# A change to a kernel

A Trainium2 kernel in Tile for eight cores. Each change is traced through the code before it is run; then its result is given, and at the end why.

## The inputs

From the reference program:

~~~python
kernel_name = 'mk_metaformer_d2_conv_nchw256_r4_5c0ffc'
~~~

The reference program's inputs, by name, type and shape, before any split over the cores:

~~~text
x: bfloat16 [4, 64, 56, 56]
L0_conv_conv1_w: bfloat16 [16, 64]
L0_conv_bn_gamma: bfloat16 [16]
L0_conv_bn_beta: bfloat16 [16]
L0_conv_bn_mean: bfloat16 [16]
L0_conv_bn_var: bfloat16 [16]
L0_conv_conv2_w: bfloat16 [196, 16]
L0_conv_conv2_b: bfloat16 [196]
L0_ffn_gate_w: bfloat16 [64, 16]
L0_ffn_gate_b: bfloat16 [16]
L0_ffn_w1: bfloat16 [16, 64, 128]
L0_ffn_w2: bfloat16 [16, 64, 128]
L0_ffn_w3: bfloat16 [16, 128, 64]
L1_conv_S1s: bfloat16 [48, 64, 3, 3]
L1_conv_S2s: bfloat16 [6, 72, 64]
L1_conv_U1s: bfloat16 [6, 8, 64]
L1_conv_U2s: bfloat16 [432, 64, 3, 3]
L1_conv_bias: bfloat16 [64]
L1_ffn_U_i: bfloat16 [64, 64]
L1_ffn_V_i: bfloat16 [64, 64]
L1_ffn_b_i: bfloat16 [64]
L1_ffn_U_f: bfloat16 [64, 64]
L1_ffn_V_f: bfloat16 [64, 64]
L1_ffn_b_f: bfloat16 [64]
L1_ffn_U_c: bfloat16 [64, 64]
L1_ffn_V_c: bfloat16 [64, 64]
L1_ffn_b_c: bfloat16 [64]
L1_ffn_U_o: bfloat16 [64, 64]
L1_ffn_V_o: bfloat16 [64, 64]
L1_ffn_b_o: bfloat16 [64]
~~~

## The kernel

This version passes the check below.

~~~python
import numpy as np
from concourse import bass, mybir
from concourse.masks import make_identity
BF = mybir.dt.bfloat16
F32 = mybir.dt.float32
H16 = mybir.dt.float16
F32R = mybir.dt.float32r
AF = mybir.ActivationFunctionType
OP = mybir.AluOpType
AX = mybir.AxisListType
W = 49
L = 7
NCH = 56
FR = 17
IR = 23
CR = 15
RC = [(0, 9), (9, 8)]
def input_shard_spec():
    return {"x": (("core_a", "core_b"), None, None, None)}
class _Ctx:
    pass
def _layernorm(k, src, parts):
    nc, ps, sb = k.nc, k.ps, k.sb
    for lo, n, dst, eps in parts:
        xc = ps.tile([128, 512], F32, tag="ps", name="xc")
        nc.tensor.matmul(xc[:, :n], lhsT=k.cen[:], rhs=src(lo, n), start=True, stop=True)
        sq = sb.tile([128, 512], F32R, tag="sq", name="sq")
        nc.scalar.activation(sq[:, :n], xc[:, :n], AF.Square)
        var = ps.tile([128, 512], F32, tag="ps", name="var")
        nc.tensor.matmul(var[:, :n], lhsT=k.avg32[:], rhs=sq[:, :n], start=True, stop=True)
        ve = sb.tile([128, 512], F32, tag="ve", name="ve")
        nc.scalar.activation(ve[:, :n], var[:, :n], AF.Identity, bias=eps[:])
        rstd = sb.tile([128, 512], F32, tag="rstd", name="rstd")
        nc.gpsimd.tensor_tensor(rstd[:, :n], ve[:, :n], k.mh[:].to_broadcast([128, n]), OP.pow)
        a, b = xc[:, :n], rstd[:, :n]
        if len(dst.shape) == 3:
            a = a.rearrange("p (r c) -> p r c", c=56)
            b = b.rearrange("p (r c) -> p r c", c=56)
        nc.vector.tensor_tensor(dst, a, b, OP.mult)
def _plan(units, dve0=0.0, act0=0.0, pool0=0.0):
    d, a, p = dve0, act0, pool0
    res = []
    for n, can2x, act_pre in units:
        a += act_pre
        opts = [(d + (120 + n) / 0.96, "D")]
        ea = a + 60 + n / 1.1
        if can2x:
            opts.append((max(d, ea) + (58 + n / 2) / 0.96, "V"))
        opts.append((max(p, ea) + 2.04 * n, "P"))
        t, w = min(opts)
        if w == "D":
            d = t
        else:
            a = ea
            if w == "V":
                d += (58 + n / 2) / 0.96
            else:
                p = t
        res.append(w)
    return res
def kernel(tc, ins, outs):
    nc = tc.nc
    out = outs[0]
    k = _Ctx()
    k.nc = nc
    with (
        tc.sbuf_pool(name="const", bufs=1) as cp,
        tc.sbuf_pool(name="work", bufs=3) as sb,
    ):
        k.sb = sb
        pid = nc.sync.partition_id()
        half = nc.sync.snap(pid % 2)
        x3b = cp.tile([128, CR * 56], F32, name="x3")
        tn = cp.tile([128, CR * 56], H16, name="tn")
        x3 = x3b
        mask = cp.tile([128, 2], F32, name="mask")
        UU = cp.tile([128, 3, 128], BF, name="UU")
        VV = cp.tile([128, 3, 128], BF, name="VV")
        BB = cp.tile([3, 128], BF, name="BB")
        sel = cp.tile([3, 3 * NCH], BF, name="sel")
        with tc.psum_pool(name="ps", bufs=6) as ps, tc.psum_pool(name="acc", bufs=2) as pacc:
            k.ps = ps
            _front(tc, k, ins, cp, sb, ps, pacc, half, mask, UU, VV, BB, sel, x3, tn)
        _recurrence(tc, k, out, cp, sb, mask, UU, VV, BB, sel, x3, tn)
def _front(tc, k, ins, cp, sb, ps, pacc, half, mask, UU, VV, BB, sel, x3, tn):
    nc = k.nc
    xin = cp.tile([128, IR, 56], BF, name="xin")
    x = ins["x"]
    nc.sync.dma_start(out=xin[0:64, 5:23, :], in_=x[0, :, bass.ds(half * 28, 18), :])
    nc.sync.dma_start(out=xin[64:128, 0:19, :], in_=x[0, :, bass.ds(half * 28 + 9, 19), :])
    nc.sync.dma_start(out=xin[0:64, 0:5, :], in_=x[0, :, bass.ds(half * 23, 5), :])
    nc.sync.dma_start(out=xin[64:128, 19:23, :], in_=x[0, :, bass.ds(half * 24 + 28, 4), :])
    w2n = cp.tile([98, 2, 16], BF, name="w2n")
    nc.scalar.dma_start(out=w2n[:], in_=ins["L0_conv_conv2_w"][:, :].rearrange("(t r) j -> r t j", t=2))
    c1n = cp.tile([16, 128], BF, name="c1n")
    for g in range(2):
        nc.scalar.dma_start(out=c1n[:, g * 64:g * 64 + 64], in_=ins["L0_conv_conv1_w"][:, :])
    b2n = cp.tile([98, 2], BF, name="b2n")
    with nc.allow_non_contiguous_dma(reason="small weights"):
        nc.scalar.dma_start(out=b2n[:], in_=ins["L0_conv_conv2_b"][:].rearrange("(t r) -> r t", t=2))
    bn = cp.tile([16, 4], BF, name="bn")
    for i, nm in enumerate(("gamma", "beta", "mean", "var")):
        nc.gpsimd.dma_start(out=bn[:, i:i + 1], in_=ins["L0_conv_bn_" + nm][:].rearrange("(p o) -> p o", o=1))
    mk = np.ones((2, 128, 2), np.float32)
    mk[0, :64, 0] = 0.0
    mk[1, 64:, 1] = 0.0
    masktab = nc.inline_tensor(mk.reshape(2, 256), name="masktab")
    nc.sync.dma_start(out=mask[:], in_=masktab[bass.ds(half, 1), :].rearrange("o (p t) -> (o p) t", t=2))
    ident = cp.tile([128, 128], BF, name="ident")
    make_identity(nc, ident[:])
    avg = cp.tile([128, 128], BF, name="avg")
    nc.vector.memset(avg[:], 0.0)
    nc.vector.memset(avg[0:64, 0:64], 1.0 / 64)
    nc.vector.memset(avg[64:128, 64:128], 1.0 / 64)
    k.cen = cp.tile([128, 128], BF, name="cen")
    nc.vector.tensor_tensor(k.cen[:], ident[:], avg[:], OP.subtract)
    k.avg32 = cp.tile([128, 128], F32R, name="avg32")
    nc.vector.tensor_copy(k.avg32[:], avg[:])
    k.mh = cp.tile([128, 1], F32, name="mh")
    nc.vector.memset(k.mh[:], -0.5)
    eps6 = cp.tile([128, 1], F32, name="eps6")
    nc.vector.memset(eps6[:], 1e-6)
    eps5 = cp.tile([128, 1], F32, name="eps5")
    nc.vector.memset(eps5[:], 1e-5)
    warm = cp.tile([128, 1], F32, name="warm")
    nc.scalar.activation(warm[:], eps5[:], AF.Silu)
    xn = cp.tile([128, IR, 62], H16, name="xn")
    nc.vector.memset(xn[:, :, 0:3], 0.0)
    nc.vector.memset(xn[:, :, 59:62], 0.0)
    idh = cp.tile([128, 128], H16, name="idh")
    nc.vector.tensor_copy(idh[:], ident[:])
    s17 = cp.tile([32, 128], F32, name="s17")
    nc.vector.memset(s17[:], 0.0)
    for q in range(4):
        nc.vector.tensor_copy(s17[:, q * 32:q * 32 + 16], ident[0:32, 0:16])
    for c in (48, 112):
        nc.vector.tensor_copy(s17[:, c:c + 1], ident[0:32, 16:17])
    w1lhs = cp.tile([128, 128], BF, name="w1lhs")
    nc.vector.memset(w1lhs[:], 0.0)
    tp = ps.tile([128, 512], F32, tag="ps", name="tp")
    nc.tensor.matmul(tp[:, 0:16], lhsT=c1n[:], rhs=ident[0:16, 0:16], start=True, stop=True)
    for g in range(2):
        pp = slice(64 * g, 64 * g + 64)
        for q in (g, g + 2):
            nc.vector.tensor_copy(w1lhs[pp, q * 32:q * 32 + 16], tp[pp, 0:16])
    w2r = cp.tile([98, 2, 2, 128], BF, name="w2r")
    nc.gpsimd.memset(w2r[:], 0.0)
    for h in range(2):
        for q in (h, h + 2):
            nc.gpsimd.tensor_copy(w2r[:, :, h, q * 32:q * 32 + 16], w2n[:])
        for c in (48, 112):
            nc.gpsimd.tensor_copy(w2r[:, :, h, c:c + 1], b2n[:].unsqueeze(2))
    w2t = cp.tile([128, 2, 196], BF, name="w2t")
    for h in range(2):
        tp = ps.tile([128, 512], F32, tag="ps", name="tp")
        for t in range(2):
            nc.tensor.matmul(tp[:, t * 98:(t + 1) * 98], lhsT=w2r[:, t, h, :], rhs=ident[0:98, 0:98], start=True, stop=True)
        nc.scalar.activation(w2t[:, h, :], tp[:, 0:196], AF.Copy)
    w2full = cp.tile([128, 49, 128], BF, name="w2full")
    w2v = w2t[:].rearrange("p h (g t) -> p t (h g)", g=4)
    for eng, t0, t1 in ((nc.vector, 0, 8), (nc.scalar, 8, 24), (nc.gpsimd, 24, 37), (nc.vector, 37, 49)):
        o = w2full[:, t0:t1, :].rearrange("p t (q c) -> p t q c", c=16)
        i = w2v[:, t0:t1, :].unsqueeze(3).to_broadcast([128, t1 - t0, 8, 16])
        if eng is nc.scalar:
            eng.activation(o, i, AF.Copy)
        else:
            eng.tensor_copy(o, i)
    bnp = cp.tile([32, 2], F32, name="bnp")
    nc.vector.memset(bnp[:, 0:1], 0.0)
    nc.vector.memset(bnp[:, 1:2], 1.0)
    bnf = cp.tile([16, 4], F32, name="bnf")
    nc.vector.tensor_copy(bnf[:], bn[:])
    nc.vector.tensor_scalar(bnp[0:16, 0:1], bnf[:, 3:4], 1e-5, None, OP.add)
    nc.gpsimd.tensor_tensor(bnp[0:16, 0:1], bnp[0:16, 0:1], k.mh[0:16], OP.pow)
    nc.vector.tensor_tensor(bnp[0:16, 0:1], bnp[0:16, 0:1], bnf[:, 0:1], OP.mult)
    nc.vector.tensor_tensor(bnp[0:16, 1:2], bnp[0:16, 0:1], bnf[:, 2:3], OP.mult)
    nc.vector.tensor_tensor(bnp[0:16, 1:2], bnf[:, 1:2], bnp[0:16, 1:2], OP.subtract)
    tp = ps.tile([128, 512], F32, tag="ps", name="tp")
    nc.tensor.matmul(tp[:, 0:2], lhsT=s17[:], rhs=bnp[:], start=True, stop=True)
    bns = cp.tile([128, 2], F32, name="bns")
    nc.vector.tensor_copy(bns[:], tp[:, 0:2])
    chunks = [(0, 8), (8, 8), (16, 7)]
    _layernorm(
        k, lambda lo, n: xin[:, lo // 56:(lo + n) // 56, :].rearrange("p r c -> p (r c)"),
        [(a * 56, n * 56, xn[:, a:a + n, 3:59], eps6) for a, n in chunks],
    )
    nc.vector.tensor_scalar(xn[:, 0:5, :], xn[:, 0:5, :], mask[:, 0:1], None, OP.mult)
    nc.vector.tensor_scalar(xn[:, 19:23, :], xn[:, 19:23, :], mask[:, 1:2], None, OP.mult)
    rr = cp.tile([128, FR, 56], H16, name="rr")
    accs = [pacc.tile([128, 512], F32, tag="acc", name=f"acc{i}") for i in range(2)]
    for r0, nr in RC:
        p1 = ps.tile([128, 512], F32, tag="ps", name="p1")
        nc.tensor.matmul(p1[:, :nr * 56], lhsT=w1lhs[:], rhs=xn[:, r0 + 3:r0 + 3 + nr, 3:59], start=True, stop=True)
        nc.scalar.activation(
            rr[:, r0:r0 + nr, :].rearrange("p r c -> p (r c)"), p1[:, :nr * 56], AF.Relu,
            bias=bns[:, 1:2], scale=bns[:, 0:1],
        )
    gw = cp.tile([128, 32], BF, name="gw")
    nc.gpsimd.memset(gw[:], 0.0)
    W1 = cp.tile([128, 16, 128], BF, name="W1")
    W2 = cp.tile([128, 16, 128], BF, name="W2")
    for p0 in (0, 64):
        nc.sync.dma_start(out=gw[p0:p0 + 64, p0 // 4:p0 // 4 + 16], in_=ins["L0_ffn_gate_w"][:, :])
        nc.sync.dma_start(out=W1[p0:p0 + 64], in_=ins["L0_ffn_w1"][:, :, :].rearrange("e d h -> d e h"))
        nc.sync.dma_start(out=W2[p0:p0 + 64], in_=ins["L0_ffn_w2"][:, :, :].rearrange("e d h -> d e h"))
    W3 = cp.tile([128, 16, 64], BF, name="W3")
    nc.sync.dma_start(out=W3[:], in_=ins["L0_ffn_w3"][:, :, :].rearrange("e h o -> h e o"))
    gb = cp.tile([119, 16], BF, name="gb")
    nc.sync.dma_start(out=gb[:], in_=ins["L0_ffn_gate_b"][:].rearrange("(o e) -> o e", o=1).to_broadcast([119, 16]))
    u2 = cp.tile([108, 4, 576], BF, name="u2")
    nc.sync.dma_start(out=u2[:], in_=ins["L1_conv_U2s"][:, :, :, :].rearrange("(q r) c a b -> r q (c a b)", q=4))
    s1 = cp.tile([48, 576], BF, name="s1")
    nc.sync.dma_start(out=s1[:], in_=ins["L1_conv_S1s"][:, :, :, :].rearrange("r c a b -> r (c a b)"))
    s2 = cp.tile([108, 4, 64], BF, name="s2")
    nc.sync.dma_start(out=s2[:], in_=ins["L1_conv_S2s"][:, :, :].rearrange("t r o -> (t r) o").rearrange("(q r) o -> r q o", q=4))
    u1 = cp.tile([48, 64], BF, name="u1")
    nc.sync.dma_start(out=u1[:], in_=ins["L1_conv_U1s"][:, :, :].rearrange("t r o -> (t r) o"))
    cbias = cp.tile([128, 1], BF, name="cbias")
    for p0 in (0, 64):
        nc.sync.dma_start(out=cbias[p0:p0 + 64, :], in_=ins["L1_conv_bias"][:].rearrange("(p o) -> p o", o=1))
    cbf = cp.tile([128, 1], F32, name="cbf")
    wc = cp.tile([128, 9, 128], BF, name="wc")
    selb = np.zeros((3, 3, NCH), np.float32)
    for i, sc in enumerate((0.5, 1.0, 0.5)):
        selb[i, i, :] = sc
    seltab = nc.inline_tensor(selb.reshape(3, 3 * NCH).copy(), name="seltab")
    self32 = cp.tile([3, 3 * NCH], F32, name="self32")
    cn = cp.tile([128, FR, 58], H16, name="cn")
    nc.gpsimd.memset(UU[:], 0.0)
    nc.gpsimd.memset(VV[:], 0.0)
    for i, g in enumerate("ico"):
        for p0 in (0, 64):
            nc.sync.dma_start(out=UU[p0:p0 + 64, i, p0:p0 + 64], in_=ins["L1_ffn_U_" + g][:, :])
            nc.sync.dma_start(out=VV[p0:p0 + 64, i, p0:p0 + 64], in_=ins["L1_ffn_V_" + g][:, :])
            nc.sync.dma_start(out=BB[i:i + 1, p0:p0 + 64], in_=ins["L1_ffn_b_" + g][:].rearrange("(o n) -> o n", o=1))
    nc.sync.dma_start(out=self32[:], in_=seltab[:, :])
    units = []
    for tap in range(49):
        for ci, (r0, nr) in enumerate(RC):
            units.append((nr * 56, (tap % 7) % 2 == 0, 0.0))
    plan = _plan(units)
    for tap in range(49):
        ky, kx = divmod(tap, 7)
        wps = []
        for ci, (r0, nr) in enumerate(RC):
            n = nr * 56
            pp = slice(64 * ci, 64 * ci + 64)
            wp = ps.tile([128, 512], F32, tag="ps", name="wp")
            nc.tensor.matmul(wp[:, :n], lhsT=w2full[pp, tap, :], rhs=rr[pp, r0:r0 + nr, :].rearrange("p r c -> p (r c)"), start=True, stop=True)
            wps.append(wp)
        for ci, (r0, nr) in enumerate(RC):
            n = nr * 56
            path = plan[tap * 2 + ci]
            wp = wps[ci]
            pr = sb.tile([128, 512], H16, tag="pr", name="pr", bufs=8)
            xs = xn[:, r0 + ky:r0 + ky + nr, kx:kx + 56]
            p3 = pr[:, :n].rearrange("p (r c) -> p r c", c=56)
            if path == "D":
                nc.vector.tensor_tensor(p3, wp[:, :n].rearrange("p (r c) -> p r c", c=56), xs, OP.mult)
            else:
                we = sb.tile([128, 512], H16, tag="we", name="we", bufs=6)
                nc.scalar.activation(we[:, :n], wp[:, :n], AF.Copy)
                eng = nc.vector if path == "V" else nc.gpsimd
                eng.tensor_tensor(p3, we[:, :n].rearrange("p (r c) -> p r c", c=56), xs, OP.mult)
            nc.tensor.matmul(accs[ci][:, :n], lhsT=idh[:], rhs=pr[:, :n], start=(tap == 0), stop=(tap == 48))
    x1 = cp.tile([128, FR * 56], F32, name="x1")
    x1b = cp.tile([128, FR * 56], H16, name="x1b")
    for (r0, nr), acc in zip(RC, accs):
        lo, n = r0 * 56, nr * 56
        xs = xin[:, r0 + 3:r0 + 3 + nr, :].rearrange("p r c -> p (r c)")
        nc.vector.tensor_tensor(x1[:, lo:lo + n], acc[:, :n], xs, OP.add)
        nc.scalar.activation(x1b[:, lo:lo + n], x1[:, lo:lo + n], AF.Copy)
    nc.vector.tensor_copy(cbf[:], cbias[:])
    nc.gpsimd.memset(wc[:], 0.0)
    nc.gpsimd.memset(cn[:, :, 0:1], 0.0)
    nc.gpsimd.memset(cn[:, :, 57:58], 0.0)
    nc.vector.tensor_copy(sel[:], self32[:])
    for i, (su, sv) in enumerate(((0.5, 0.25), (1.0, 0.5), (0.5, 0.25))):
        if su != 1.0:
            nc.gpsimd.tensor_scalar_mul(UU[:, i, :], UU[:, i, :], su)
        nc.gpsimd.tensor_scalar_mul(VV[:, i, :], VV[:, i, :], sv)
    for t0, nt in ((0, 5), (5, 4)):
        wp = ps.tile([128, 512], F32, tag="ps", name="wcp")
        for t in range(nt):
            for q in range(5):
                src = s1[:, :] if q == 4 else u2[:, q, :]
                kk = 48 if q == 4 else 108
                l = src.rearrange("p (c t) -> p t c", t=9)[:, t0 + t, :]
                nc.tensor.matmul(wp[0:64, t * 64:(t + 1) * 64], lhsT=l, rhs=(u1[:] if q == 4 else s2[:, q, :]), start=(q == 0), stop=(q == 4))
        for g in range(2):
            pp = slice(g * 64, (g + 1) * 64)
            nc.scalar.activation(
                wc[pp, t0:t0 + nt, g * 64:(g + 1) * 64], wp[0:64, 0:nt * 64].rearrange("p (t o) -> p t o", o=64), AF.Copy, scale=1.0 / 12
            )
    fch = [(r0 * 56, nr * 56) for r0, nr in RC]
    gwp = ps.tile([128, 512], F32, tag="ps", name="gwp")
    nc.tensor.matmul(gwp[:, 0:32], lhsT=k.cen[:], rhs=gw[:], start=True, stop=True)
    gwc = cp.tile([128, 32], F32, name="gwc")
    nc.scalar.activation(gwc[:], gwp[:, 0:32], AF.Copy)
    av2 = cp.tile([128, 2], F32, name="av2")
    nc.gpsimd.memset(av2[:], 0.0)
    nc.gpsimd.memset(av2[0:64, 0:1], 1.0 / 64)
    nc.gpsimd.memset(av2[64:128, 1:2], 1.0 / 64)
    t1 = cp.tile([128, FR * 56], H16, name="t1")
    xq = cp.tile([128, FR * 56], F32, name="xq")
    for lo, n in fch:
        xc = ps.tile([128, 512], F32, tag="ps", name="xc")
        nc.tensor.matmul(xc[:, :n], lhsT=k.cen[:], rhs=x1b[:, lo:lo + n], start=True, stop=True)
        nc.scalar.activation(xq[:, lo:lo + n], xc[:, :n], AF.Square)
        sq = sb.tile([128, 512], F32R, tag="sq", name="sq")
        nc.scalar.activation(sq[:, :n], xc[:, :n], AF.Square)
        var = ps.tile([128, 512], F32, tag="ps", name="var")
        nc.tensor.matmul(var[:, :n], lhsT=k.avg32[:], rhs=sq[:, :n], start=True, stop=True)
        ve = sb.tile([128, 512], F32, tag="ve", name="ve")
        nc.scalar.activation(ve[:, :n], var[:, :n], AF.Identity, bias=eps5[:])
        rstd = sb.tile([128, 512], F32, tag="rstd", name="rstd")
        nc.gpsimd.tensor_tensor(rstd[:, :n], ve[:, :n], k.mh[:].to_broadcast([128, n]), OP.pow)
        nc.vector.tensor_tensor(t1[:, lo:lo + n], xc[:, :n], rstd[:, :n], OP.mult)
    lg = ps.tile([128, 512], F32, tag="ps", name="lg")
    for t in range(8):
        ts = slice(t * 119, (t + 1) * 119)
        nc.tensor.matmul(lg[0:119, t * 32:(t + 1) * 32], lhsT=x1[:, ts], rhs=gwc[:], start=True, stop=True)
        nc.tensor.matmul(lg[0:119, 256 + t * 2:258 + t * 2], lhsT=xq[:, ts], rhs=av2[:], start=True, stop=True)
    vt = cp.tile([119, 16], F32, name="vt")
    nc.vector.tensor_scalar(vt[:], lg[0:119, 256:272], 1e-5, None, OP.add)
    nc.gpsimd.tensor_tensor(vt[:], vt[:], k.mh[0:119].to_broadcast([119, 16]), OP.pow)
    lgs = cp.tile([119, 16, 16], F32, name="lgs")
    nc.vector.tensor_tensor(
        lgs[:], lg[0:119, 0:256].rearrange("p (t e) -> p t e", e=16), vt[:].unsqueeze(2).to_broadcast([119, 16, 16]), OP.mult
    )
    nc.vector.tensor_tensor(lgs[:], lgs[:], gb[:].unsqueeze(1).to_broadcast([119, 16, 16]), OP.add)
    m8 = cp.tile([119, 16, 8], F32, name="m8")
    for t in range(16):
        nc.vector.max(m8[:, t, :], lgs[:, t, :])
    df = cp.tile([119, 16], F32, name="df")
    nc.vector.tensor_tensor(df[:], m8[:, :, 0], m8[:, :, 1], OP.subtract)
    th = cp.tile([119, 16], F32, name="th")
    nc.scalar.activation(th[:], df[:], AF.Tanh, scale=0.5)
    d2 = cp.tile([119, 16], F32, name="d2")
    nc.vector.tensor_scalar(d2[:], th[:], -0.5, 0.5, OP.mult, OP.add)
    sl = cp.tile([119, 16, 16], F32, name="sl")
    dm = cp.tile([119, 16, 16], F32, name="dm")
    nc.vector.tensor_tensor(sl[:], lgs[:], m8[:, :, 1:2].to_broadcast([119, 16, 16]), OP.is_ge)
    nc.vector.tensor_tensor(dm[:], lgs[:], m8[:, :, 0:1].to_broadcast([119, 16, 16]), OP.is_ge)
    nc.vector.tensor_tensor(sl[:], sl[:], d2[:].unsqueeze(2).to_broadcast([119, 16, 16]), OP.mult)
    nc.vector.tensor_tensor(dm[:], dm[:], th[:].unsqueeze(2).to_broadcast([119, 16, 16]), OP.mult)
    dd = cp.tile([119, 16, 16], H16, name="dd")
    nc.vector.tensor_tensor(dd[:], dm[:], sl[:], OP.add)
    dT = cp.tile([32, FR * 56], H16, name="dT")
    tp = ps.tile([128, 1024], H16, tag="ps", name="tpd")
    for t in range(8):
        nc.tensor.transpose(tp[0:32, t * 120:t * 120 + 119], dd[:, 2 * t:2 * t + 2, :].rearrange("p g e -> p (g e)"), idh[0:119, 0:119])
    nc.vector.tensor_copy(dT[:].rearrange("p (t n) -> p t n", n=119), tp[0:32, 0:960].rearrange("p (t n) -> p t n", n=120)[:, :, 0:119])
    dram = nc.dram_tensor("dscr", [32, FR * 56], H16)
    nc.sync.dma_start(out=dram[:, :], in_=dT[:])
    xd = cp.tile([128, 16, FR * 56], H16, name="xd")
    EB = 4
    for e in range(0, 16, EB):
        for g in range(2):
            eng = nc.sync
            eng.dma_start(
                out=xd[g * 64:(g + 1) * 64, e:e + EB, :].rearrange("p e n -> p (e n)"),
                in_=dram[g * 16 + e:g * 16 + e + EB, :].rearrange("(o e) n -> o (e n)", o=1).to_broadcast([64, EB * FR * 56]),
            )
    oacc = [pacc.tile([128, 512], F32, tag="acc", name=f"oacc{i}") for i in range(2)]
    fu = [(e, ci, g) for e in range(16) for ci in range(2) for g in range(2)]
    plan = _plan([(fch[ci][1], True, 460.0) for e, ci, g in fu], dve0=9000.0, pool0=9000.0 + 16000.0)
    stiles = {}
    LEAD = 26
    for j in range(len(fu) + LEAD):
        if j < len(fu):
            e, ci, g = u = fu[j]
            lo, n = fch[ci]
            pp = slice(g * 64, (g + 1) * 64)
            h1 = ps.tile([128, 512], F32, tag="ps", name="h1")
            nc.tensor.matmul(h1[:, :n], lhsT=W1[pp, e, :], rhs=t1[pp, lo:lo + n], start=True, stop=True)
            s = sb.tile([128, 512], H16, tag="s", name="s", bufs=32)
            nc.scalar.activation(s[:, :n], h1[:, :n], AF.Silu)
            stiles[u] = s
        i = j - LEAD
        if i < 0:
            continue
        e, ci, g = u = fu[i]
        lo, n = fch[ci]
        pp = slice(g * 64, (g + 1) * 64)
        if ci == 0 and g == 0:
            eng = nc.gpsimd if e >= 4 else nc.vector
            eng.tensor_tensor(xd[:, e, :], xd[:, e, :], t1[:], OP.mult)
        h2 = ps.tile([128, 512], F32, tag="ps", name="h2")
        nc.tensor.matmul(h2[:, :n], lhsT=W2[pp, e, :], rhs=xd[pp, e, lo:lo + n], start=True, stop=True)
        s = stiles[u]
        hd = sb.tile([128, 512], H16, tag="hd", name="hd", bufs=6)
        if plan[i] == "D":
            nc.vector.tensor_tensor(hd[:, :n], h2[:, :n], s[:, :n], OP.mult)
        else:
            he = sb.tile([128, 512], H16, tag="we", name="he", bufs=6)
            nc.scalar.activation(he[:, :n], h2[:, :n], AF.Copy)
            (nc.vector if plan[i] == "V" else nc.gpsimd).tensor_tensor(hd[:, :n], he[:, :n], s[:, :n], OP.mult)
        nc.tensor.matmul(oacc[ci][pp, :n], lhsT=W3[:, e, :], rhs=hd[:, :n], start=(e == 0), stop=(e == 15))
    x2 = cp.tile([128, FR * 56], F32, name="x2")
    x2b = cp.tile([128, FR * 56], H16, name="x2b")
    for (lo, n), oa in zip(fch, oacc):
        nc.vector.tensor_tensor(x2[:, lo:lo + n], oa[:, :n], x1[:, lo:lo + n], OP.add)
        nc.scalar.activation(x2b[:, lo:lo + n], x2[:, lo:lo + n], AF.Copy)
    _layernorm(
        k, lambda lo, n: x2b[:, lo:lo + n],
        [(lo, n, cn[:, lo // 56:(lo + n) // 56, 1:57], eps6) for lo, n in fch],
    )
    nc.vector.tensor_scalar(cn[:, 0:2, :], cn[:, 0:2, :], mask[:, 0:1], None, OP.mult)
    nc.vector.tensor_scalar(cn[:, 16:17, :], cn[:, 16:17, :], mask[:, 1:2], None, OP.mult)
    x3b = cp.tile([128, CR * 56], H16, name="x3b")
    cch = [(0, 7), (7, 8)]
    for r0, nr in cch:
        n = nr * 56
        cpn = ps.tile([128, 512], F32, tag="ps", name="cpn")
        for tap in range(9):
            dy, dx = divmod(tap, 3)
            nc.tensor.matmul(
                cpn[:, :n], lhsT=wc[:, tap, :], rhs=cn[:, r0 + dy:r0 + dy + nr, dx:dx + 56],
                start=(tap == 0), stop=(tap == 8),
            )
        lo = r0 * 56
        nc.vector.scalar_tensor_tensor(x3[:, lo:lo + n], cpn[:, :n], cbf[:], x2[:, 56 + lo:56 + lo + n], OP.add, OP.add)
        nc.scalar.activation(x3b[:, lo:lo + n], x3[:, lo:lo + n], AF.Copy)
    _layernorm(
        k, lambda lo, n: x3b[:, lo:lo + n],
        [(r0 * 56, nr * 56, tn[:, r0 * 56:(r0 + nr) * 56], eps5) for r0, nr in cch],
    )
def _recurrence(tc, k, out, cp, sb, mask, UU, VV, BB, sel, x3, tn):
    nc = k.nc
    tnk = tn[:].rearrange("p (k l) -> p k l", l=L)
    Hb = cp.tile([128, 2 * NCH, L], H16, name="Hb")
    st = []
    for g in range(2):
        hw = cp.tile([128, NCH], H16, name=f"hw{g}")
        C = cp.tile([128, NCH], H16, name=f"C{g}")
        Q = cp.tile([128, NCH], H16, name=f"Q{g}")
        for t in (hw, C, Q):
            nc.vector.memset(t[:], 0.0)
        st.append([hw, C, Q, hw[:]])
    with tc.psum_pool(name="lp", bufs=2) as lp:
        for s in range(W + L):
            for g in range(2):
                hw, C, Q, hcur = st[g]
                c0 = g * NCH + 1 + s // L
                xt = tnk[:, c0:c0 + NCH, s % L]
                pig = lp.tile([128, 512], F32, tag=f"ig{g}", name="pig")
                po = lp.tile([128, 512], F32, tag=f"o{g}", name="po")
                nc.tensor.matmul(pig[:, 0:2 * NCH], lhsT=BB[:], rhs=sel[:, 0:2 * NCH], start=True, stop=False)
                nc.tensor.matmul(po[:, 0:NCH], lhsT=BB[:], rhs=sel[:, 2 * NCH:3 * NCH], start=True, stop=False)
                dst = [pig[:, 0:NCH], pig[:, NCH:2 * NCH], po[:, 0:NCH]]
                for q in range(3):
                    nc.tensor.matmul(dst[q], lhsT=UU[:, q, :], rhs=xt, start=False, stop=False)
                for q in range(3):
                    nc.tensor.matmul(dst[q], lhsT=VV[:, q, :], rhs=hcur, start=False, stop=(q > 0))
                G = sb.tile([128, 2, NCH], H16, tag=f"G{g}", name="G")
                nc.scalar.activation(G[:].rearrange("p g n -> p (g n)"), pig[:, 0:2 * NCH], AF.Tanh)
                O = sb.tile([128, NCH], H16, tag=f"O{g}", name="O")
                nc.scalar.activation(O[:], po[:, 0:NCH], AF.Tanh)
                P = sb.tile([128, NCH], H16, tag=f"P{g}", name="P")
                nc.vector.scalar_tensor_tensor(P[:], G[:, 0, :], 1.0, G[:, 1, :], OP.add, OP.mult)
                nc.vector.tensor_tensor(C[:], P[:], Q[:], OP.add)
                T = sb.tile([128, NCH], H16, tag=f"T{g}", name="T")
                nc.scalar.activation(T[:], C[:], AF.Tanh, scale=0.5)
                O1 = sb.tile([128, NCH], H16, tag=f"O1{g}", name="O1")
                nc.vector.tensor_scalar(O1[:], O[:], 1.0, None, OP.add)
                hcur = hw[:] if s < W else Hb[:, g * NCH:(g + 1) * NCH, s - W]
                nc.vector.tensor_tensor(hcur, O1[:], T[:], OP.mult)
                if g == 0 and s < W and (s + 1) % L == 0:
                    ch = (W - (s + 1)) // L
                    nc.vector.tensor_scalar(hw[:, ch:ch + 1], hw[:, ch:ch + 1], mask[:, 0:1], None, OP.mult)
                    nc.vector.tensor_scalar(C[:, ch:ch + 1], C[:, ch:ch + 1], mask[:, 0:1], None, OP.mult)
                if s < W + L - 1:
                    nc.vector.scalar_tensor_tensor(Q[:], hcur, 0.5, C[:], OP.mult, OP.mult)
                st[g][3] = hcur
    of = out[:, :, :, :].rearrange("b c h w -> b c (h w)")
    N2 = NCH * L
    for g in range(2):
        res = cp.tile([128, N2], BF, name=f"res{g}")
        nc.vector.scalar_tensor_tensor(
            res[:], Hb[:, g * NCH:(g + 1) * NCH, :].rearrange("p k l -> p (k l)"), 0.5, x3[:, 56 + g * N2:56 + (g + 1) * N2], OP.mult, OP.add
        )
        every = cp.tile([128, 8, N2], BF, name=f"every{g}")
        with tc.collective(replica_groups=[list(range(8))], shared_outs=[every[:]], sems=1) as cc:
            (recv,) = cc.sems
            cc.remote_dma_broadcast_einops(every[:], res[:], remote_sem=recv, repeat="R p f -> S p R f")
            cc.wait_inc(recv, 16, acquire=[every[:]])
        for pg in range(2):
            for hf in range(2):
                eng = nc.sync if pg == 0 else nc.scalar
                lo = hf * 1568 + pg * 784 + g * N2
                eng.dma_start(
                    out=of[:, :, lo:lo + N2].rearrange("b c n -> c b n"),
                    in_=every[pg * 64:(pg + 1) * 64, :, :].rearrange("p (b h) n -> p b h n", h=2)[:, :, hf, :],
                )
~~~

## The check

Each version is built for the chip and then run in the instruction-level simulator with its race detector on. The run must end, and the outputs must be finite and agree with the reference within bounds. A version can fail by a data race, a semaphore race, a deadlock, NaN or inf, wrong values, a read of memory that it has not written, or a refusal by the build. The simulator fills memory that was never written with NaN and refuses most reads of bytes that still belong to an earlier tile. Tile gives a tile its slot at its first write; tiles of one tag take their slots in the order in which the code first writes them, while other ready work may be reordered; a deadlock over slots is found when the kernel is built.

## Change 1, to the kernel above

~~~diff
--- before.py
+++ after.py
@@ -19,24 +19,37 @@
     return {"x": (("core_a", "core_b"), None, None, None)}
 class _Ctx:
     pass
-def _layernorm(k, src, parts):
+def _layernorm(k, src, parts, keep_sq=None):
     nc, ps, sb = k.nc, k.ps, k.sb
+    xcs, lnvs = [], []
     for lo, n, dst, eps in parts:
         xc = ps.tile([128, 512], F32, tag="ps", name="xc")
         nc.tensor.matmul(xc[:, :n], lhsT=k.cen[:], rhs=src(lo, n), start=True, stop=True)
+        if keep_sq is not None:
+            nc.scalar.activation(keep_sq[:, lo:lo + n], xc[:, :n], AF.Square)
         sq = sb.tile([128, 512], F32R, tag="sq", name="sq")
         nc.scalar.activation(sq[:, :n], xc[:, :n], AF.Square)
         var = ps.tile([128, 512], F32, tag="ps", name="var")
         nc.tensor.matmul(var[:, :n], lhsT=k.avg32[:], rhs=sq[:, :n], start=True, stop=True)
-        ve = sb.tile([128, 512], F32, tag="ve", name="ve")
-        nc.scalar.activation(ve[:, :n], var[:, :n], AF.Identity, bias=eps[:])
+        xcs.append((xc, var))
+    for (lo, n, dst, eps), (xc, var) in zip(parts, xcs):
+        lnv = sb.tile([128, 512], F32, tag="lnv", name="lnv")
+        nc.scalar.activation(lnv[:, :n], var[:, :n], AF.Ln, bias=eps[:])
+        lnvs.append(lnv)
+    return xcs, lnvs
+def _layernorm_out(k, parts, xcs, lnvs):
+    nc, sb = k.nc, k.sb
+    for (lo, n, dst, eps), (xc, var), lnv in zip(parts, xcs, lnvs):
         rstd = sb.tile([128, 512], F32, tag="rstd", name="rstd")
-        nc.gpsimd.tensor_tensor(rstd[:, :n], ve[:, :n], k.mh[:].to_broadcast([128, n]), OP.pow)
+        nc.scalar.activation(rstd[:, :n], lnv[:, :n], AF.Exp, scale=-0.5)
         a, b = xc[:, :n], rstd[:, :n]
         if len(dst.shape) == 3:
             a = a.rearrange("p (r c) -> p r c", c=56)
             b = b.rearrange("p (r c) -> p r c", c=56)
         nc.vector.tensor_tensor(dst, a, b, OP.mult)
+    k.last = rstd
+def _preload(k, func, after):
+    k.nc.scalar.activation(k.warm[:], after, func)
 def _plan(units, dve0=0.0, act0=0.0, pool0=0.0):
     d, a, p = dve0, act0, pool0
     res = []
@@ -116,14 +129,12 @@
     nc.vector.tensor_tensor(k.cen[:], ident[:], avg[:], OP.subtract)
     k.avg32 = cp.tile([128, 128], F32R, name="avg32")
     nc.vector.tensor_copy(k.avg32[:], avg[:])
-    k.mh = cp.tile([128, 1], F32, name="mh")
-    nc.vector.memset(k.mh[:], -0.5)
     eps6 = cp.tile([128, 1], F32, name="eps6")
     nc.vector.memset(eps6[:], 1e-6)
     eps5 = cp.tile([128, 1], F32, name="eps5")
     nc.vector.memset(eps5[:], 1e-5)
-    warm = cp.tile([128, 1], F32, name="warm")
-    nc.scalar.activation(warm[:], eps5[:], AF.Silu)
+    k.warm = cp.tile([128, 1], F32, name="warm")
+    _preload(k, AF.Ln, eps5[:])
     xn = cp.tile([128, IR, 62], H16, name="xn")
     nc.vector.memset(xn[:, :, 0:3], 0.0)
     nc.vector.memset(xn[:, :, 59:62], 0.0)
@@ -170,8 +181,12 @@
     nc.vector.memset(bnp[:, 1:2], 1.0)
     bnf = cp.tile([16, 4], F32, name="bnf")
     nc.vector.tensor_copy(bnf[:], bn[:])
-    nc.vector.tensor_scalar(bnp[0:16, 0:1], bnf[:, 3:4], 1e-5, None, OP.add)
-    nc.gpsimd.tensor_tensor(bnp[0:16, 0:1], bnp[0:16, 0:1], k.mh[0:16], OP.pow)
+    nc.scalar.activation(bnp[0:16, 0:1], bnf[:, 3:4], AF.Ln, bias=eps5[0:16, :])
+    chunks = [(0, 8), (8, 8), (16, 7)]
+    parts = [(a * 56, n * 56, xn[:, a:a + n, 3:59], eps6) for a, n in chunks]
+    mid = _layernorm(k, lambda lo, n: xin[:, lo // 56:(lo + n) // 56, :].rearrange("p r c -> p (r c)"), parts)
+    nc.scalar.activation(bnp[0:16, 0:1], bnp[0:16, 0:1], AF.Exp, scale=-0.5)
+    _layernorm_out(k, parts, *mid)
     nc.vector.tensor_tensor(bnp[0:16, 0:1], bnp[0:16, 0:1], bnf[:, 0:1], OP.mult)
     nc.vector.tensor_tensor(bnp[0:16, 1:2], bnp[0:16, 0:1], bnf[:, 2:3], OP.mult)
     nc.vector.tensor_tensor(bnp[0:16, 1:2], bnf[:, 1:2], bnp[0:16, 1:2], OP.subtract)
@@ -179,11 +194,6 @@
     nc.tensor.matmul(tp[:, 0:2], lhsT=s17[:], rhs=bnp[:], start=True, stop=True)
     bns = cp.tile([128, 2], F32, name="bns")
     nc.vector.tensor_copy(bns[:], tp[:, 0:2])
-    chunks = [(0, 8), (8, 8), (16, 7)]
-    _layernorm(
-        k, lambda lo, n: xin[:, lo // 56:(lo + n) // 56, :].rearrange("p r c -> p (r c)"),
-        [(a * 56, n * 56, xn[:, a:a + n, 3:59], eps6) for a, n in chunks],
-    )
     nc.vector.tensor_scalar(xn[:, 0:5, :], xn[:, 0:5, :], mask[:, 0:1], None, OP.mult)
     nc.vector.tensor_scalar(xn[:, 19:23, :], xn[:, 19:23, :], mask[:, 1:2], None, OP.mult)
     rr = cp.tile([128, FR, 56], H16, name="rr")
@@ -263,6 +273,8 @@
                 eng = nc.vector if path == "V" else nc.gpsimd
                 eng.tensor_tensor(p3, we[:, :n].rearrange("p (r c) -> p r c", c=56), xs, OP.mult)
             nc.tensor.matmul(accs[ci][:, :n], lhsT=idh[:], rhs=pr[:, :n], start=(tap == 0), stop=(tap == 48))
+        if tap == 40:
+            _preload(k, AF.Ln, pr[:, 0:1])
     x1 = cp.tile([128, FR * 56], F32, name="x1")
     x1b = cp.tile([128, FR * 56], H16, name="x1b")
     for (r0, nr), acc in zip(RC, accs):
@@ -303,27 +315,18 @@
     nc.gpsimd.memset(av2[64:128, 1:2], 1.0 / 64)
     t1 = cp.tile([128, FR * 56], H16, name="t1")
     xq = cp.tile([128, FR * 56], F32, name="xq")
-    for lo, n in fch:
-        xc = ps.tile([128, 512], F32, tag="ps", name="xc")
-        nc.tensor.matmul(xc[:, :n], lhsT=k.cen[:], rhs=x1b[:, lo:lo + n], start=True, stop=True)
-        nc.scalar.activation(xq[:, lo:lo + n], xc[:, :n], AF.Square)
-        sq = sb.tile([128, 512], F32R, tag="sq", name="sq")
-        nc.scalar.activation(sq[:, :n], xc[:, :n], AF.Square)
-        var = ps.tile([128, 512], F32, tag="ps", name="var")
-        nc.tensor.matmul(var[:, :n], lhsT=k.avg32[:], rhs=sq[:, :n], start=True, stop=True)
-        ve = sb.tile([128, 512], F32, tag="ve", name="ve")
-        nc.scalar.activation(ve[:, :n], var[:, :n], AF.Identity, bias=eps5[:])
-        rstd = sb.tile([128, 512], F32, tag="rstd", name="rstd")
-        nc.gpsimd.tensor_tensor(rstd[:, :n], ve[:, :n], k.mh[:].to_broadcast([128, n]), OP.pow)
-        nc.vector.tensor_tensor(t1[:, lo:lo + n], xc[:, :n], rstd[:, :n], OP.mult)
+    parts = [(lo, n, t1[:, lo:lo + n], eps5) for lo, n in fch]
+    mid = _layernorm(k, lambda lo, n: x1b[:, lo:lo + n], parts, keep_sq=xq)
     lg = ps.tile([128, 512], F32, tag="ps", name="lg")
     for t in range(8):
         ts = slice(t * 119, (t + 1) * 119)
         nc.tensor.matmul(lg[0:119, t * 32:(t + 1) * 32], lhsT=x1[:, ts], rhs=gwc[:], start=True, stop=True)
         nc.tensor.matmul(lg[0:119, 256 + t * 2:258 + t * 2], lhsT=xq[:, ts], rhs=av2[:], start=True, stop=True)
     vt = cp.tile([119, 16], F32, name="vt")
-    nc.vector.tensor_scalar(vt[:], lg[0:119, 256:272], 1e-5, None, OP.add)
-    nc.gpsimd.tensor_tensor(vt[:], vt[:], k.mh[0:119].to_broadcast([119, 16]), OP.pow)
+    nc.scalar.activation(vt[:], lg[0:119, 256:272], AF.Ln, bias=eps5[0:119, :])
+    nc.scalar.activation(vt[:], vt[:], AF.Exp, scale=-0.5)
+    _layernorm_out(k, parts, *mid)
+    _preload(k, AF.Silu, k.last[:, 0:1])
     lgs = cp.tile([119, 16, 16], F32, name="lgs")
     nc.vector.tensor_tensor(
         lgs[:], lg[0:119, 0:256].rearrange("p (t e) -> p t e", e=16), vt[:].unsqueeze(2).to_broadcast([119, 16, 16]), OP.mult
@@ -374,7 +377,7 @@
             pp = slice(g * 64, (g + 1) * 64)
             h1 = ps.tile([128, 512], F32, tag="ps", name="h1")
             nc.tensor.matmul(h1[:, :n], lhsT=W1[pp, e, :], rhs=t1[pp, lo:lo + n], start=True, stop=True)
-            s = sb.tile([128, 512], H16, tag="s", name="s", bufs=32)
+            s = sb.tile([128, 512], H16, tag="s", name="s", bufs=30)
             nc.scalar.activation(s[:, :n], h1[:, :n], AF.Silu)
             stiles[u] = s
         i = j - LEAD
@@ -397,15 +400,16 @@
             nc.scalar.activation(he[:, :n], h2[:, :n], AF.Copy)
             (nc.vector if plan[i] == "V" else nc.gpsimd).tensor_tensor(hd[:, :n], he[:, :n], s[:, :n], OP.mult)
         nc.tensor.matmul(oacc[ci][pp, :n], lhsT=W3[:, e, :], rhs=hd[:, :n], start=(e == 0), stop=(e == 15))
+    _preload(k, AF.Ln, stiles[fu[-1]][:, 0:1])
     x2 = cp.tile([128, FR * 56], F32, name="x2")
     x2b = cp.tile([128, FR * 56], H16, name="x2b")
     for (lo, n), oa in zip(fch, oacc):
         nc.vector.tensor_tensor(x2[:, lo:lo + n], oa[:, :n], x1[:, lo:lo + n], OP.add)
         nc.scalar.activation(x2b[:, lo:lo + n], x2[:, lo:lo + n], AF.Copy)
-    _layernorm(
-        k, lambda lo, n: x2b[:, lo:lo + n],
-        [(lo, n, cn[:, lo // 56:(lo + n) // 56, 1:57], eps6) for lo, n in fch],
-    )
+    parts = [(lo, n, cn[:, lo // 56:(lo + n) // 56, 1:57], eps6) for lo, n in fch]
+    mid = _layernorm(k, lambda lo, n: x2b[:, lo:lo + n], parts)
+    _layernorm_out(k, parts, *mid)
+    _preload(k, AF.Ln, k.last[:, 0:1])
     nc.vector.tensor_scalar(cn[:, 0:2, :], cn[:, 0:2, :], mask[:, 0:1], None, OP.mult)
     nc.vector.tensor_scalar(cn[:, 16:17, :], cn[:, 16:17, :], mask[:, 1:2], None, OP.mult)
     x3b = cp.tile([128, CR * 56], H16, name="x3b")
@@ -422,10 +426,10 @@
         lo = r0 * 56
         nc.vector.scalar_tensor_tensor(x3[:, lo:lo + n], cpn[:, :n], cbf[:], x2[:, 56 + lo:56 + lo + n], OP.add, OP.add)
         nc.scalar.activation(x3b[:, lo:lo + n], x3[:, lo:lo + n], AF.Copy)
-    _layernorm(
-        k, lambda lo, n: x3b[:, lo:lo + n],
-        [(r0 * 56, nr * 56, tn[:, r0 * 56:(r0 + nr) * 56], eps5) for r0, nr in cch],
-    )
+    parts = [(r0 * 56, nr * 56, tn[:, r0 * 56:(r0 + nr) * 56], eps5) for r0, nr in cch]
+    mid = _layernorm(k, lambda lo, n: x3b[:, lo:lo + n], parts)
+    _layernorm_out(k, parts, *mid)
+    _preload(k, AF.Tanh, k.last[:, 0:1])
 def _recurrence(tc, k, out, cp, sb, mask, UU, VV, BB, sel, x3, tn):
     nc = k.nc
     tnk = tn[:].rearrange("p (k l) -> p k l", l=L)
~~~

### Trace

1. The diff in order.
 - `_layernorm` splits in two. Phase one makes xc and var (PSUM tag "ps") and sq, optionally writes `keep_sq`, then writes `lnv` (new SBUF tag) by Ln. `_layernorm_out` makes `rstd` by Exp, writes dst and sets `k.last`.
 - `_preload(k, func, after)` is new: one ScalarE activation from `after` into `k.warm`.
 - `k.mh` goes; `warm` becomes `k.warm` and takes Ln of `eps5`.
 - BN scale: Ln and Exp in `bnp[0:16, 0:1]`; the input layernorm moves up around the Exp.
 - Tap loop: at `tap == 40`, Ln of `pr[:, 0:1]` goes into `k.warm`.
 - FFN norm: helper with `keep_sq=xq`; `vt` by Ln and Exp; Silu preload.
 - Tag "s": 32 to 30 buffers. After the FFN loop, Ln of `stiles[fu[-1]][:, 0:1]`.
 - Two later layernorms are split, with preloads Ln and Tanh from `k.last`.

2. Does phase one run out of "ps" slots (bufs=6)? The first call has three parts. The first writes run xc0, var0, xc1, var1, xc2, var2, so six tiles fill six slots. Each var ends at its Ln; each xc ends at its multiply in `_layernorm_out`. The seventh tile is `tp` for `bns`, first written after `_layernorm_out` in the code, and var0's slot is free once Ln0 runs. Ln0 needs only var0 and `eps6`. Earlier `tp` tiles end at copies that do not depend on these. No cycle.

3. The FFN call has two parts: xc0, var0, xc1, var1, then `lg`, which makes five. `gwp` ends at the copy into `gwc`, written earlier. `lg` needs `xq`, filled in phase one by `nc.scalar.activation(keep_sq[:, lo:lo + n], xc[:, :n], AF.Square)`. The `vt` Ln follows `lg`, and the Exps in `_layernorm_out` need only `lnv`. The order closes. The last two calls hold at most four tiles, with cpn tiles ending at the `x3` writes.

4. SBUF tags: "lnv" has three buffers, with three tiles in the first call and two later; each ends at its Exp. "sq" ends at the var matmul. "rstd" has three, and the last lives on to the preload that reads `k.last`; the next call needs at most two more and waits on that preload alone. In bytes, tag "ve" (3 × 2048) leaves and "lnv" (3 × 2048) comes, while "s" drops 2 × 1024, so no space is added.

5. Is 30 enough for "s"? LEAD is 26. At j = 26 the 27th s is written before unit 0 reads its own: 27 live. At j = 63 the tile of unit 63 is written, and units 37 to 63 are live: 27 again. The final preload reads `stiles[fu[-1]]`, whose tile no later "s" displaces. It fits.

6. Does any reader of `k.mh` remain? The four pow sites were in `_layernorm`, the BN scale, the FFN norm and `vt`; all are replaced. `eps5` and `eps6` are memset ahead of their first use. `chunks` and `parts` are set before use; `k.last` is set at the end of each `_layernorm_out`.

7. The BN values: `bnp[0:16, 0:1]` takes Ln(var + 1e-5), then Exp(-0.5 · that), which is the former power. The multiply by `bnf[:, 0:1]` follows. The Exp and the multiply are in program order on one buffer, which Tile tracks. Ln reads a positive argument if the variance is positive, which the former pow also needed. The layernorm variances are averages of squares plus eps, so Ln stays finite; `vt` sees `lg` columns of averaged squares plus 1e-5, likewise.

8. Operands: ScalarE reads PSUM (`var`, `lg`) and SBUF, with [P,1] biases of matching partition ranges. xn's multiply, now ahead of `bns`, still precedes the mask writes. `x1` and `gwc` are untouched. All are legal.

9. The preloads, each taken for its value. `eps5`: Ln(1e-5), finite. `k.last` under Ln: rstd is an Exp, positive. `k.last` under Silu or Tanh: finite. Left are the two Ln preloads with other sources.

10. What sign does `pr[:, 0:1]` have at tap 40? divmod(40, 7) gives ky = 5, kx = 5. After the inner loop, `pr` is the ci = 1 tile with r0 = 9, so column 0 is a weight times `xn[:, 14, 5]`. Row 14 is outside the masked rows and padded column 5 is image column 2, real data. `xn` is centred over 64 channels, so both signs occur over the partitions of each half; the generated weight is signed also. Over 128 partitions, negative products are all but certain. `_preload` executes `k.nc.scalar.activation(k.warm[:], after, func)` with no scale or bias, so Ln of a negative value gives NaN, and Ln of a zero gives -inf.

11. The FFN preload: `s` is Silu(h1), negative wherever h1 is negative. Column 0 has 128 hidden units, so negative values are again practically certain and `k.warm` gets NaN.

12. Does that NaN reach an output? `k.warm` is only written: the only lines naming it are its tile() and `_preload`. No later arithmetic takes it, so outputs stay finite. The check's fault list names NaN or inf without limiting it to the outputs, and the forecast's option includes one on the way. The ScalarE instruction at tap 40 itself produces it. Whether the simulator inspects each written value is not in the printed lines. The Trainium skill's ScalarE page says special results come from the function's table but gives no entry for Ln of a negative.

13. Weighing. Slots, space, ordering and names close. The one thing that departs from a clean run is Ln on signed data, at tap 40 first and after the FFN second, on every schedule. If values on the way are inspected, the run stops at the first; if only the outputs are, the version gives correct results. The forecast is a NaN from the tap-40 preload, with a pass as the alternative.

Verdict before the run: it produces NaN or inf (chance of passing: 34 in 100).

### Result

The version produced NaN or inf.

~~~text
concourse.bass_interp.WorkerFailure: Worker process crashed during simulation: 1 (exit code 1), 2 (exit code 1), 3 (exit code 1), 4 (exit code 1), 5 (exit code 1), 6 (exit code 1), 7 (exit code 1), 8 (exit code 1)
Worker 1 raised bass_rust.NonfiniteError: dt.float16@pr_824_set:[[512, 128], [1, 1]]_acted has 63 nan elements, 49.21875%
(The other workers' errors are in this exception's `raised`, and on stderr.)
~~~

## Trying a fix

Step 10 found it: `dt.float16@pr_824_set` is the H16 `pr[:, 0:1]` read by Ln at tap 40, and its 63 nan elements of 128 (49.21875%) are negative products. Step 11's `stiles` source has the same slip. A positive argument in `_preload` mends both and keeps their placement.

~~~diff
--- before.py
+++ after.py
@@ -50,5 +50,5 @@
     k.last = rstd
 def _preload(k, func, after):
-    k.nc.scalar.activation(k.warm[:], after, func)
+    k.nc.scalar.activation(k.warm[:], after, func, bias=k.eps5[:], scale=1e-30)
 def _plan(units, dve0=0.0, act0=0.0, pool0=0.0):
     d, a, p = dve0, act0, pool0
@@ -134,4 +134,5 @@
     eps5 = cp.tile([128, 1], F32, name="eps5")
     nc.vector.memset(eps5[:], 1e-5)
+    k.eps5 = eps5
     k.warm = cp.tile([128, 1], F32, name="warm")
     _preload(k, AF.Ln, eps5[:])
~~~

Every preload still reads its source, but the argument is 1e-30 times a finite value plus 1e-5. An H16 source adds under 1e-25, so Ln stays near -11.5; Silu and Tanh stay finite. The bias is a [128, 1] tile set before the first preload, and no slot is added. What remains is a numerical or race fault that the stop at tap 40 hid; the slot order already built, so a pass is likely. Chance of passing: 88 in 100.

The patched version passed the check.

The run confirms that the helper's new argument ends the nonfinite stop and that no later fault beyond step 11's was hidden behind it; the patched version was not run on a chip. The patch cures the bad argument and gives up no part of the change. It does not test the second Ln preload alone, since one line mends both. Those two calls, at `tap == 40` and after the FFN loop, were another place to mend.

## Why change 1 failed

The rule that decides the case is that the result of a ScalarE activation must be finite even if nobody reads it: the simulator stopped at the ScalarE instruction itself, as the message shows, and not at an output. The skill's ScalarE page gives func(scale * in + bias), so scale and bias alone can keep the argument positive while `after` is still read and keeps the instruction in its place.

Before the change the kernel used no Ln: its one dummy activation was Silu of `eps5`, and the norms took their power on GpSimd from a variance plus eps.

`k.warm` is written by `_preload` and read by no printed line, so no output depends on it. On a chip whatever value the instruction wrote would stay in that unused tile, so only the checker objects. The patch therefore removes the NaN from that tile and changes no output.

The trace in hindsight. The forecast was right, and step 10 decided it. Step 4 is wrong in one detail that changes nothing: three "rstd" buffers hold the retained tile and the next call's two together, so that call need not wait on the preload, and no preload reads the first call's last "rstd". The doubt in step 12, "Whether the simulator inspects each written value", rested on unseen behaviour; the result settles it for a ScalarE activation, since the run stops although `k.warm` feeds nothing. The second fault, in step 11, was not reached in the failing version.

To carry over. When a dummy activation is added to load a table or fix an order, check that its function is finite on the operand's real sign and range, even if nobody reads the result; the simulator rejected this one for NaN in such a tile.
